# DLRM tower with a two-layer CIN: new assignment of the eight second-layer product groups to Pool, Vector and full-fp32 handling

A Trainium2 kernel in raw Bass, reviewed for correctness before it was run.

## The reference

~~~python
import numpy as np
import jax
import jax.numpy as jnp
def _softmax(x, axis=-1):
    return jax.nn.softmax(x, axis=axis)
def _gelu(x):
    return jax.nn.gelu(x, approximate=True)
def _silu(x):
    return jax.nn.silu(x)
def _sigmoid(x):
    return jax.nn.sigmoid(x)
def _layernorm(x, axis=-1, eps=1e-05):
    m = jnp.mean(x, axis=axis, keepdims=True)
    v = jnp.var(x, axis=axis, keepdims=True)
    return (x - m) / jnp.sqrt(v + eps)
def _scatter_add(tgt, idx, src, axis=0):
    return tgt.at[idx].add(src)
def _segment_sum(src, seg, n):
    return jax.ops.segment_sum(src, seg, n)
kernel_name = 'mk_dlrm_tower_d1_rec_r8_902fcd'
def setup_inputs(seed: int=0):
    np.random.seed(seed)
    _w = jnp.asarray
    def _rec_inputs():
        import jax
        import jax.numpy as jnp
        _tk = jax.random.key(seed)
        dense_ctx = jax.random.normal(jax.random.fold_in(_tk, 190), (1024, 16), jnp.float32)
        ids = jnp.stack([jax.random.randint(jax.random.fold_in(_tk, 200 + f), (1024,), 0, v, jnp.int32) for f, v in enumerate([125000, 125000, 125000, 1250, 1000, 1000, 1250, 12500, 1250, 125000, 1000, 125000, 1000, 12500, 1250, 12500, 12500, 1250, 1250, 125000, 125000, 12500, 12500, 1250, 1000, 1000, 12500, 1250, 1250, 1000, 1000, 1250])], axis=1)
        tbl_0 = 0.05 * jax.random.normal(jax.random.fold_in(_tk, 500 + 0), (125000, 32), jnp.float32)
        tbl_1 = 0.05 * jax.random.normal(jax.random.fold_in(_tk, 500 + 1), (125000, 32), jnp.float32)
        tbl_2 = 0.05 * jax.random.normal(jax.random.fold_in(_tk, 500 + 2), (125000, 32), jnp.float32)
        tbl_3 = 0.05 * jax.random.normal(jax.random.fold_in(_tk, 500 + 3), (1250, 32), jnp.float32)
        tbl_4 = 0.05 * jax.random.normal(jax.random.fold_in(_tk, 500 + 4), (1000, 32), jnp.float32)
        tbl_5 = 0.05 * jax.random.normal(jax.random.fold_in(_tk, 500 + 5), (1000, 32), jnp.float32)
        tbl_6 = 0.05 * jax.random.normal(jax.random.fold_in(_tk, 500 + 6), (1250, 32), jnp.float32)
        tbl_7 = 0.05 * jax.random.normal(jax.random.fold_in(_tk, 500 + 7), (12500, 32), jnp.float32)
        tbl_8 = 0.05 * jax.random.normal(jax.random.fold_in(_tk, 500 + 8), (1250, 32), jnp.float32)
        tbl_9 = 0.05 * jax.random.normal(jax.random.fold_in(_tk, 500 + 9), (125000, 32), jnp.float32)
        tbl_10 = 0.05 * jax.random.normal(jax.random.fold_in(_tk, 500 + 10), (1000, 32), jnp.float32)
        tbl_11 = 0.05 * jax.random.normal(jax.random.fold_in(_tk, 500 + 11), (125000, 32), jnp.float32)
        tbl_12 = 0.05 * jax.random.normal(jax.random.fold_in(_tk, 500 + 12), (1000, 32), jnp.float32)
        tbl_13 = 0.05 * jax.random.normal(jax.random.fold_in(_tk, 500 + 13), (12500, 32), jnp.float32)
        tbl_14 = 0.05 * jax.random.normal(jax.random.fold_in(_tk, 500 + 14), (1250, 32), jnp.float32)
        tbl_15 = 0.05 * jax.random.normal(jax.random.fold_in(_tk, 500 + 15), (12500, 32), jnp.float32)
        tbl_16 = 0.05 * jax.random.normal(jax.random.fold_in(_tk, 500 + 16), (12500, 32), jnp.float32)
        tbl_17 = 0.05 * jax.random.normal(jax.random.fold_in(_tk, 500 + 17), (1250, 32), jnp.float32)
        tbl_18 = 0.05 * jax.random.normal(jax.random.fold_in(_tk, 500 + 18), (1250, 32), jnp.float32)
        tbl_19 = 0.05 * jax.random.normal(jax.random.fold_in(_tk, 500 + 19), (125000, 32), jnp.float32)
        tbl_20 = 0.05 * jax.random.normal(jax.random.fold_in(_tk, 500 + 20), (125000, 32), jnp.float32)
        tbl_21 = 0.05 * jax.random.normal(jax.random.fold_in(_tk, 500 + 21), (12500, 32), jnp.float32)
        tbl_22 = 0.05 * jax.random.normal(jax.random.fold_in(_tk, 500 + 22), (12500, 32), jnp.float32)
        tbl_23 = 0.05 * jax.random.normal(jax.random.fold_in(_tk, 500 + 23), (1250, 32), jnp.float32)
        tbl_24 = 0.05 * jax.random.normal(jax.random.fold_in(_tk, 500 + 24), (1000, 32), jnp.float32)
        tbl_25 = 0.05 * jax.random.normal(jax.random.fold_in(_tk, 500 + 25), (1000, 32), jnp.float32)
        tbl_26 = 0.05 * jax.random.normal(jax.random.fold_in(_tk, 500 + 26), (12500, 32), jnp.float32)
        tbl_27 = 0.05 * jax.random.normal(jax.random.fold_in(_tk, 500 + 27), (1250, 32), jnp.float32)
        tbl_28 = 0.05 * jax.random.normal(jax.random.fold_in(_tk, 500 + 28), (1250, 32), jnp.float32)
        tbl_29 = 0.05 * jax.random.normal(jax.random.fold_in(_tk, 500 + 29), (1000, 32), jnp.float32)
        tbl_30 = 0.05 * jax.random.normal(jax.random.fold_in(_tk, 500 + 30), (1000, 32), jnp.float32)
        tbl_31 = 0.05 * jax.random.normal(jax.random.fold_in(_tk, 500 + 31), (1250, 32), jnp.float32)
        _rk = jax.random.fold_in(_tk, 7)
        W_top1 = 0.0606339 * jax.random.normal(jax.random.fold_in(_tk, 801), (272, 512), jnp.float32)
        W_top2 = 0.0441942 * jax.random.normal(jax.random.fold_in(_tk, 802), (512, 256), jnp.float32)
        W_top3 = 0.0625 * jax.random.normal(jax.random.fold_in(_tk, 803), (256, 1), jnp.float32)
        b_top1 = jnp.zeros((512,), jnp.float32)
        b_top2 = jnp.zeros((256,), jnp.float32)
        return (dense_ctx, ids, tbl_0, tbl_1, tbl_2, tbl_3, tbl_4, tbl_5, tbl_6, tbl_7, tbl_8, tbl_9, tbl_10, tbl_11, tbl_12, tbl_13, tbl_14, tbl_15, tbl_16, tbl_17, tbl_18, tbl_19, tbl_20, tbl_21, tbl_22, tbl_23, tbl_24, tbl_25, tbl_26, tbl_27, tbl_28, tbl_29, tbl_30, tbl_31, W_top1, b_top1, W_top2, b_top2, W_top3)
    dense_ctx, ids, tbl_0, tbl_1, tbl_2, tbl_3, tbl_4, tbl_5, tbl_6, tbl_7, tbl_8, tbl_9, tbl_10, tbl_11, tbl_12, tbl_13, tbl_14, tbl_15, tbl_16, tbl_17, tbl_18, tbl_19, tbl_20, tbl_21, tbl_22, tbl_23, tbl_24, tbl_25, tbl_26, tbl_27, tbl_28, tbl_29, tbl_30, tbl_31, W_top1, b_top1, W_top2, b_top2, W_top3 = _rec_inputs()
    def _L0_rec_setup():
        import jax, jax.numpy as jnp
        import numpy as np
        B, F, D = (512, 32, 32)
        LAYER_SIZE = [128, 128]
        def _cin_forward(inputs, filters):
            x0 = inputs
            prev = inputs
            outs = []
            for W in filters:
                z = jnp.einsum('bhd,bmd->bhmd', x0, prev)
                b, h, m, d = z.shape
                z = z.reshape(b, h * m, d)
                cur = jnp.einsum('bpd,pn->bnd', z, W[0])
                cur = jax.nn.relu(cur)
                prev = cur
                outs.append(cur)
            result = jnp.concatenate(outs, axis=1)
            return jnp.sum(result, axis=-1)
        key = jax.random.key(seed)
        k1, k2, k3 = jax.random.split(key, 3)
        inputs = jax.random.normal(k1, (B, F, D), dtype=jnp.float32)
        field_nums = [F] + LAYER_SIZE
        filter_0 = jax.random.normal(k2, (1, field_nums[0] * field_nums[0], field_nums[1]), dtype=jnp.float32) * 0.05
        filter_1 = jax.random.normal(k3, (1, field_nums[0] * field_nums[1], field_nums[2]), dtype=jnp.float32) * 0.05
        return {'inputs': inputs, 'filter_0': filter_0, 'filter_1': filter_1}
    _L0_rec_all = _L0_rec_setup()
    _L0_rec_in = {k: v for k, v in _L0_rec_all.items() if k in ('filter_0', 'filter_1')}
    del _L0_rec_all
    return {'dense_ctx': dense_ctx, 'ids': ids, 'tbl_0': tbl_0, 'tbl_1': tbl_1, 'tbl_2': tbl_2, 'tbl_3': tbl_3, 'tbl_4': tbl_4, 'tbl_5': tbl_5, 'tbl_6': tbl_6, 'tbl_7': tbl_7, 'tbl_8': tbl_8, 'tbl_9': tbl_9, 'tbl_10': tbl_10, 'tbl_11': tbl_11, 'tbl_12': tbl_12, 'tbl_13': tbl_13, 'tbl_14': tbl_14, 'tbl_15': tbl_15, 'tbl_16': tbl_16, 'tbl_17': tbl_17, 'tbl_18': tbl_18, 'tbl_19': tbl_19, 'tbl_20': tbl_20, 'tbl_21': tbl_21, 'tbl_22': tbl_22, 'tbl_23': tbl_23, 'tbl_24': tbl_24, 'tbl_25': tbl_25, 'tbl_26': tbl_26, 'tbl_27': tbl_27, 'tbl_28': tbl_28, 'tbl_29': tbl_29, 'tbl_30': tbl_30, 'tbl_31': tbl_31, 'W_top1': W_top1, 'b_top1': b_top1, 'W_top2': W_top2, 'b_top2': b_top2, 'W_top3': W_top3, 'L0_rec_filter_0': _L0_rec_in['filter_0'], 'L0_rec_filter_1': _L0_rec_in['filter_1']}
def reference(dense_ctx, ids, tbl_0, tbl_1, tbl_2, tbl_3, tbl_4, tbl_5, tbl_6, tbl_7, tbl_8, tbl_9, tbl_10, tbl_11, tbl_12, tbl_13, tbl_14, tbl_15, tbl_16, tbl_17, tbl_18, tbl_19, tbl_20, tbl_21, tbl_22, tbl_23, tbl_24, tbl_25, tbl_26, tbl_27, tbl_28, tbl_29, tbl_30, tbl_31, W_top1, b_top1, W_top2, b_top2, W_top3, L0_rec_filter_0, L0_rec_filter_1):
    import jax
    import jax.numpy as jnp
    def _L0_rec_ref(inputs, filter_0, filter_1):
        import jax, jax.numpy as jnp
        import numpy as np
        B, F, D = (512, 32, 32)
        LAYER_SIZE = [128, 128]
        def _cin_forward(inputs, filters):
            x0 = inputs
            prev = inputs
            outs = []
            for W in filters:
                z = jnp.einsum('bhd,bmd->bhmd', x0, prev)
                b, h, m, d = z.shape
                z = z.reshape(b, h * m, d)
                cur = jnp.einsum('bpd,pn->bnd', z, W[0])
                cur = jax.nn.relu(cur)
                prev = cur
                outs.append(cur)
            result = jnp.concatenate(outs, axis=1)
            return jnp.sum(result, axis=-1)
        return _cin_forward(inputs, (filter_0, filter_1))
    e = jnp.stack([tbl_0[ids[:, 0]], tbl_1[ids[:, 1]], tbl_2[ids[:, 2]], tbl_3[ids[:, 3]], tbl_4[ids[:, 4]], tbl_5[ids[:, 5]], tbl_6[ids[:, 6]], tbl_7[ids[:, 7]], tbl_8[ids[:, 8]], tbl_9[ids[:, 9]], tbl_10[ids[:, 10]], tbl_11[ids[:, 11]], tbl_12[ids[:, 12]], tbl_13[ids[:, 13]], tbl_14[ids[:, 14]], tbl_15[ids[:, 15]], tbl_16[ids[:, 16]], tbl_17[ids[:, 17]], tbl_18[ids[:, 18]], tbl_19[ids[:, 19]], tbl_20[ids[:, 20]], tbl_21[ids[:, 21]], tbl_22[ids[:, 22]], tbl_23[ids[:, 23]], tbl_24[ids[:, 24]], tbl_25[ids[:, 25]], tbl_26[ids[:, 26]], tbl_27[ids[:, 27]], tbl_28[ids[:, 28]], tbl_29[ids[:, 29]], tbl_30[ids[:, 30]], tbl_31[ids[:, 31]]], axis=1)
    z = _L0_rec_ref(e, L0_rec_filter_0, L0_rec_filter_1)
    z = z.reshape(z.shape[0], -1)
    h = jnp.concatenate([z, dense_ctx], axis=1)
    h = jnp.maximum(h @ W_top1 + b_top1, 0.0)
    h = jnp.maximum(h @ W_top2 + b_top2, 0.0)
    y = h @ W_top3
    return y
_drawn_inputs = setup_inputs
def setup_inputs(seed=0):
    import zlib
    import numpy as np
    out = dict(_drawn_inputs(seed))
    spreads = {'b_top1': (0.0, 0.434), 'b_top2': (0.0, 0.427)}
    factors = {'tbl_0': 6.035,
     'tbl_1': 5.982,
     'tbl_2': 6.174,
     'tbl_3': 6.432,
     'tbl_4': 6.187,
     'tbl_5': 6.234,
     'tbl_6': 6.238,
     'tbl_7': 6.036,
     'tbl_8': 6.042,
     'tbl_9': 5.811,
     'tbl_10': 5.89,
     'tbl_11': 6.028,
     'tbl_12': 5.803,
     'tbl_13': 5.606,
     'tbl_14': 5.826,
     'tbl_15': 5.834,
     'tbl_16': 6.425,
     'tbl_17': 6.16,
     'tbl_18': 5.868,
     'tbl_19': 6.179,
     'tbl_20': 6.073,
     'tbl_21': 5.839,
     'tbl_22': 6.203,
     'tbl_23': 6.153,
     'tbl_24': 6.484,
     'tbl_25': 6.02,
     'tbl_26': 5.805,
     'tbl_27': 6.062,
     'tbl_28': 6.336,
     'tbl_29': 6.013,
     'tbl_30': 6.137,
     'tbl_31': 5.783,
     'L0_rec_filter_1': 8.0}
    for name, (base, spread) in spreads.items():
        noise = np.random.default_rng([zlib.crc32(name.encode()), seed]).standard_normal(out[name].shape)
        drawn = base * np.exp(spread * noise) if base else spread * noise
        out[name] = jnp.asarray(drawn.astype(out[name].dtype))
    for name, factor in factors.items():
        out[name] = (out[name] * factor).astype(out[name].dtype)
    return out
~~~

## The kernel before

This version passed the check below.

~~~python
from contextlib import ExitStack
import concourse.bass as bass
from concourse import mybir
F32 = mybir.dt.float32
F32R = mybir.dt.float32r
BF16 = mybir.dt.bfloat16
I32 = mybir.dt.int32
U32 = mybir.dt.uint32
ALU = mybir.AluOpType
ACT = mybir.ActivationFunctionType
AX = mybir.AxisListType
P = 128
FIELDS = 32
DIM = 32
BATCH = 1024
N1 = 128
N2 = 128
COLS = 512
B_TILE = COLS // DIM
TILES = BATCH // B_TILE
BLOCKS = BATCH // P
T_BLOCK = TILES // BLOCKS
PARTS = 3
XROWS = PARTS * FIELDS
H_CHUNK = 4
M_CHUNK = P // H_CHUNK
GROUPS = FIELDS // H_CHUNK
MG = N1 // M_CHUNK
GCOLS = MG * COLS
SHIFTS = FIELDS // 2 // H_CHUNK
HALF = FIELDS // 2
KINDS = "PVPFPPFP"
LEAD = {"P": 5, "V": 5, "F": 2}
FULL = [g for g in range(GROUPS) if KINDS[g] == "F"]
SPLIT = [g for g in range(GROUPS) if KINDS[g] != "F"]
ON_POOL = [g for g in range(GROUPS) if KINDS[g] == "P"]
ON_DVE = [g for g in range(GROUPS) if KINDS[g] == "V"]
Z_RING = 3
HI_RING = 4
LO_RING = 3
MAKES = [[((s + LEAD[kind]) // GROUPS, g) for kind in "FVP" for g in range(GROUPS)
          if KINDS[g] == kind and (s + LEAD[kind]) % GROUPS == g] for s in range(GROUPS)]
ORDER = [made for step in MAKES for made in step]
AHEAD_OF = {g: ahead for ahead, g in ORDER}
FIRST = [g for ahead, g in ORDER if ahead]
LAST = [g for ahead, g in ORDER if not ahead]
assert [g for _, g in ORDER if g in SPLIT] == sorted(SPLIT, key=lambda g: (AHEAD_OF[g], g))
TOP1 = 512
TOP2 = 256
CTX = 16
def ring_slot(parity, g, size):
    return (len(SPLIT) * parity + SPLIT.index(g)) % size
def slot_before(parity, g, size):
    at = len(SPLIT) * parity + SPLIT.index(g)
    back = next(n for n in range(1, 2 * len(SPLIT) + 1) if (at - n) % (2 * len(SPLIT)) % size == at % size)
    r = SPLIT.index(g) - back
    return -(r // len(SPLIT)), SPLIT[r % len(SPLIT)]
def build_dlrm(nc, ctx_t, ids, tables, w_top1, b_top1, w_top2, b_top2, w_top3, filt0, filt0_t, filt1, selectors, out):
    es = ExitStack()
    with es:
        def sb(name, shape, dt):
            return es.enter_context(nc.sbuf_tensor(name, shape, dt))
        def sem(name):
            return es.enter_context(nc.semaphore(name))
        ids_sb = sb("ids_sb", [P, BLOCKS, FIELDS], I32)
        idx_now = sb("idx_now", [P, FIELDS], I32)
        emb = sb("emb", [P, FIELDS, DIM], F32)
        emb_t = sb("emb_t", [P, DIM, 32], F32)
        parts = sb("parts", [P, PARTS, 2, DIM, B_TILE], BF16)
        xs = sb("xs", [XROWS, 2 * T_BLOCK * COLS], BF16)
        sel = sb("sel", [XROWS, 14, P], BF16)
        rep = sb("rep", [P, COLS], F32)
        z1 = sb("z1", [P, MG, COLS], F32)
        z1_half = sb("z1_half", [3 * 32, COLS], F32)
        half_hl = sb("half_hl", [3 * 32, COLS], F32R)
        w0_lhh = sb("w0_lhh", [3 * 32, N1], F32R)
        w0 = sb("w0", [P, SHIFTS + 1, N1], F32)
        w1_hi = sb("w1_hi", [P, GROUPS, MG, N2], F32R)
        w1_lo = sb("w1_lo", [P, GROUPS, MG, N2], F32R)
        w1_full = sb("w1_full", [P, len(FULL), MG, N2], F32)
        prev = sb("prev", [P, 2, MG, COLS], F32)
        z = sb("z", [P, Z_RING + 1, GCOLS], F32)
        z_hi = sb("z_hi", [P, HI_RING, GCOLS], F32R)
        z_lo = sb("z_lo", [P, LO_RING, GCOLS], F32R)
        cur2 = sb("cur2", [P, DIM, B_TILE], F32)
        sums = sb("sums", [P, 2, BATCH], F32)
        bias1 = sb("bias1", [P, TOP1 // P], F32)
        bias2 = sb("bias2", [P, TOP2 // P], F32)
        w3 = sb("w3", [P, TOP2 // P], F32)
        w0_t = z[:, Z_RING, 0:(SHIFTS + 1) * N1].rearrange("p (s n) -> p s n", n=N1)
        t1_w = z[:, 0, 0:2 * TOP1].rearrange("p (k n) -> p k n", k=2)
        t1_wc = z[0:CTX, 0, 2 * TOP1:3 * TOP1]
        t2_w = z[:, 1, 0:4 * TOP2].rearrange("p (k n) -> p k n", k=4)
        ctx_sb = z[0:CTX, 1, 4 * TOP2:4 * TOP2 + BATCH]
        emb_tiles = emb_t[:].rearrange("p d (s b) -> p s d b", s=2)
        y = emb_t[0:1, :, :].rearrange("p d b -> p (d b)")
        ps = es.enter_context(nc.psum_tensor("ps", [P, 8, COLS], F32))
        X_BANK, S_BANK, ACC1, ACC2 = 0, 2, 4, 6
        ids_in = sem("ids_in")
        w0_in = sem("w0_in")
        w1_in = sem("w1_in")
        sel_in = sem("sel_in")
        small_in = sem("small_in")
        tower_in = sem("tower_in")
        idx_ready = sem("idx_ready")
        gathered = sem("gathered")
        emb_taken = sem("emb_taken")
        part_ready = sem("part_ready")
        rest_ready = sem("rest_ready")
        parts_ready = sem("parts_ready")
        xs_first = sem("xs_first")
        xs_ready = sem("xs_ready")
        sel_ready = sem("sel_ready")
        w0_ready = sem("w0_ready")
        w1_hi_ready = sem("w1_hi_ready")
        w1_lo_ready = sem("w1_lo_ready")
        s_ready = sem("s_ready")
        rep_ready = sem("rep_ready")
        z1_ready = sem("z1_ready")
        half_hi = sem("half_hi")
        half_lo = sem("half_lo")
        w0_hi = sem("w0_hi")
        w0_lo = sem("w0_lo")
        l1_done = sem("l1_done")
        relu1_done = sem("relu1_done")
        sum1_done = sem("sum1_done")
        turned = [sem(f"turned_{x}") for x in ("even", "odd")]
        x_ready = sem("x_ready")
        z_ready = sem("z_ready")
        hi_ready = sem("hi_ready")
        lo_pool = sem("lo_pool")
        lo_dve = sem("lo_dve")
        mm_done = sem("mm_done")
        acc2_free = sem("acc2_free")
        cur2_free = sem("cur2_free")
        t_mm = sem("t_mm")
        t_act = sem("t_act")
        y_out = sem("y_out")
        TURN_DMAS = 2 * (MG - 1)
        XS_DMAS = 4 * PARTS
        def spread_to(k):
            return 16 * XS_DMAS * k + 16 * (XS_DMAS - PARTS)
        def groups_to(t, g):
            return GROUPS * t + (g + 1)
        def made_to(t, g):
            if isinstance(t, int) and t == 0 and AHEAD_OF[g]:
                return FIRST.index(g) + 1
            if isinstance(t, int) and t == TILES - 1 and not AHEAD_OF[g]:
                return len(FIRST) + GROUPS * t + LAST.index(g) + 1
            return GROUPS * (t - AHEAD_OF[g]) + (len(FIRST) + ORDER.index((AHEAD_OF[g], g)) + 1)
        def rank(kind, t, g):
            return len(kind) * t + (kind.index(g) + 1)
        def z_slot(parity, g):
            return Z_RING if g in FULL else ring_slot(parity, g, Z_RING)
        def x_bank(t, g):
            order = FIRST.index(g) if isinstance(t, int) and t == 0 and AHEAD_OF[g] else (
                len(FIRST) + LAST.index(g) if isinstance(t, int) and t == TILES - 1 and not AHEAD_OF[g] else
                len(FIRST) + ORDER.index((AHEAD_OF[g], g)))
            return X_BANK + order % 2
        def reused(t, g, size):
            return not (isinstance(t, int) and slot_before(t % 2, g, size)[0] > t)
        def makes(t, parity, s):
            return [(t + ahead, g, parity ^ ahead) for ahead, g in MAKES[s]
                    if not (ahead and isinstance(t, int) and t == TILES - 1)]
        def at_start(t):
            return isinstance(t, int) and t == 0
        def every_tile(eng, tile):
            tile(0, 0, True)
            with eng.Fori(0, (TILES - 4) // 2) as i:
                tile(2 * i + 1, 1, True)
                tile(2 * i + 2, 0, True)
            tile(TILES - 3, 1, True)
            tile(TILES - 2, 0, False)
            tile(TILES - 1, 1, False)
        def every_tile_by_block(eng, tile):
            tile(0, 0, True)
            with eng.Fori(0, BLOCKS - 1) as k:
                tile(T_BLOCK * k + 1, 1, True)
                tile(T_BLOCK * k + 2, 0, True, k + 1)
                with eng.Fori(0, 3) as i:
                    tile(T_BLOCK * k + 2 * i + 3, 1, True)
                    tile(T_BLOCK * k + 2 * i + 4, 0, True)
            with eng.Fori(0, 2) as i:
                tile(TILES - T_BLOCK + 2 * i + 1, 1, True)
                tile(TILES - T_BLOCK + 2 * i + 2, 0, True)
            tile(TILES - 3, 1, True)
            tile(TILES - 2, 0, False)
            tile(TILES - 1, 1, False)
        block = es.enter_context(nc.Block())
        @block.sync
        def _(sp):
            sp.dma_start(ids_sb[:], ids.rearrange("(k p) f -> p k f", p=P)).then_inc(ids_in, 16)
            sp.dma_start(z[0:XROWS, 2, 0:14 * P], selectors).then_inc(sel_in, 16)
            sp.dma_start(w0[:], filt0).then_inc(w0_in, 16)
            sp.dma_start(w0_t, filt0_t).then_inc(w0_in, 16)
            sp.dma_start(z[:, 0:2, :], filt1.rearrange("p (r c) -> p r c", r=2)).then_inc(w1_in, 16)
            for n, g in enumerate(FULL):
                sp.dma_start(w1_full[:, n, :, :].rearrange("p m n -> p (m n)"),
                             filt1[:, g * MG * N2:(g + 1) * MG * N2]).then_inc(small_in, 16)
            with nc.allow_non_contiguous_dma(reason="a few hundred bias and weight elements"):
                sp.dma_start(bias1[:], b_top1.rearrange("(c p) -> p c", p=P)).then_inc(small_in, 16)
                sp.dma_start(bias2[:], b_top2.rearrange("(c p) -> p c", p=P)).then_inc(small_in, 16)
                sp.dma_start(w3[:], w_top3.rearrange("(c p) o -> p (c o)", p=P)).then_inc(small_in, 16)
            def value(x):
                return x if isinstance(x, int) else sp.snap(x)
            def spread_parts(k):
                ready = value(k + 1)
                places = [value((k % 2) * (T_BLOCK * COLS) + q * 2 * COLS) for q in range(4)]
                sp.wait_ge(parts_ready, ready)
                for q, at in enumerate(places):
                    for part in range(PARTS):
                        sp.dma_start(xs[part * FIELDS:(part + 1) * FIELDS, bass.ds(at, 2 * COLS)],
                                     parts[q * 32:(q + 1) * 32, part, :, :, :].rearrange("p s d b -> p (s d b)")
                                     ).then_inc(xs_first if isinstance(k, int) and q == 0 else xs_ready, 16)
            def turn_prev(t, parity):
                ready = value(t + 1)
                sp.wait_ge(relu1_done, ready)
                for turn in range(1, MG):
                    cut = P - turn * M_CHUNK
                    sp.dma_start(prev[0:cut, parity, turn, :],
                                 prev[turn * M_CHUNK:P, parity, 0, :]).then_inc(turned[parity], 16)
                    sp.dma_start(prev[cut:P, parity, turn, :],
                                 prev[0:turn * M_CHUNK, parity, 0, :]).then_inc(turned[parity], 16)
            spread_parts(0)
            turn_prev(0, 0)
            turn_prev(1, 1)
            def tile(t, parity, more, block=None):
                if not at_start(t) and not (isinstance(t, int) and t == TILES - 1):
                    turn_prev(t + 1, 1 - parity)
                if block is not None:
                    spread_parts(block)
            every_tile_by_block(sp, tile)
            for g in SPLIT[-3:-1]:
                if g in ON_POOL:
                    sp.wait_ge(lo_pool, rank(ON_POOL, TILES - 1, g))
                else:
                    sp.wait_ge(lo_dve, rank(ON_DVE, TILES - 1, g))
            sp.dma_start(t1_w, w_top1[0:2 * P, :].rearrange("(k p) n -> p k n", p=P)).then_inc(tower_in, 16)
            sp.dma_start(t1_wc, w_top1[2 * P:2 * P + CTX, :]).then_inc(tower_in, 16)
            sp.dma_start(ctx_sb, ctx_t).then_inc(tower_in, 16)
            sp.dma_start(t2_w, w_top2.rearrange("(k p) n -> p k n", p=P)).then_inc(tower_in, 16)
            sp.wait_ge(t_act, 14)
            sp.dma_start(out.rearrange("b o -> o b"), y).then_inc(y_out, 16)
            sp.wait_ge(y_out, 16)
        @block.gpsimd
        def _(pool):
            def gather(k, fields, idx):
                for f in fields:
                    nc.gpsimd.indirect_dma_start(
                        emb[:, f, :], None, tables[f],
                        bass.IndirectOffsetOnAxis(idx[:, f:f + 1].bitcast(U32), 0)).then_inc(gathered, 16)
            pool.wait_ge(ids_in, 16)
            gather(0, range(FIELDS), ids_sb[:, 0, :])
            nc.gpsimd.tensor_copy(idx_now[:], ids_sb[:, 1, :]).then_inc(idx_ready, 1)
            pool.wait_ge(idx_ready, 1)
            pool.wait_ge(emb_taken, 1)
            gather(1, range(29), idx_now)
            def low_part(t, g, parity):
                if g not in ON_POOL:
                    return
                pool.wait_ge(hi_ready, rank(SPLIT, t, g))
                back, used = slot_before(parity, g, LO_RING)
                if reused(t, g, LO_RING):
                    pool.wait_ge(mm_done, groups_to(t - back, used))
                nc.gpsimd.tensor_tensor(z_lo[:, ring_slot(parity, g, LO_RING), :], z[:, z_slot(parity, g), :],
                                        z_hi[:, ring_slot(parity, g, HI_RING), :].bitcast(F32),
                                        ALU.subtract).then_inc(lo_pool, 1)
            for g in FIRST:
                low_part(0, g, 0)
            def tile(t, parity, k=None, fields=()):
                left = list(fields)
                for s in range(GROUPS):
                    for made in makes(t, parity, s):
                        low_part(*made)
                        if left and made[1] in ON_POOL:
                            gather(k, [left.pop(0)], idx_now)
                if left:
                    gather(k, left, idx_now)
            shares = [5, 5, 5, 5, 5, 4, 3, 0]
            by_tile = [range(sum(shares[:n]), sum(shares[:n + 1])) for n in range(T_BLOCK)]
            def half_before(k):
                for n in range(2):
                    tile(T_BLOCK * k + n + 1, (n + 1) % 2, k + 1, by_tile[6 + n])
            def half_after(k, more):
                if more:
                    pool.wait_ge(gathered, 16 * FIELDS * (k + 2))
                    nc.gpsimd.tensor_copy(idx_now[:], ids_sb[:, bass.ds(k + 2, 1), :].rearrange(
                        "p o f -> p (o f)")).then_inc(idx_ready, 1)
                    pool.wait_ge(idx_ready, k + 2)
                    pool.wait_ge(emb_taken, k + 2)
                for n in range(6):
                    tile(T_BLOCK * k + n + 3, (n + 1) % 2, k + 2, by_tile[n] if more else ())
            tile(0, 0)
            with pool.Fori(0, BLOCKS - 2) as k:
                half_before(k)
                half_after(k, True)
            half_before(BLOCKS - 2)
            half_after(BLOCKS - 2, False)
            with pool.Fori(0, (T_BLOCK - 2) // 2) as i:
                tile(TILES - T_BLOCK + 2 * i + 1, 1)
                tile(TILES - T_BLOCK + 2 * i + 2, 0)
            tile(TILES - 1, 1)
        @block.scalar
        def _(act):
            act.wait_ge(sel_in, 16)
            nc.scalar.activation(sel[:].rearrange("p k n -> p (k n)"), z[0:XROWS, 2, 0:14 * P],
                                 ACT.Copy).then_inc(sel_ready, 1)
            act.wait_ge(w0_ready, 1)
            nc.scalar.activation(w0_lhh[:], w0[0:96, SHIFTS, :], ACT.Copy).then_inc(w0_hi, 1)
            act.wait_ge(w1_in, 16)
            nc.scalar.activation(w1_hi[:].rearrange("p (r g) m n -> p r (g m n)", r=2), z[:, 0:2, :],
                                 ACT.Copy).then_inc(w1_hi_ready, 1)
            act.wait_ge(w1_hi_ready, 1)
            act.sem_inc(acc2_free, 2)
            def take_rep(t, first=False):
                act.wait_ge(s_ready, 4 * t + 1)
                if not first:
                    act.wait_ge(z1_ready, 3 * t)
                nc.scalar.activation(rep[:], ps[:, S_BANK, :], ACT.Copy).then_inc(rep_ready, 1)
            def relu1(t, parity, first=False):
                act.wait_ge(l1_done, t + 1)
                if not first:
                    act.wait_ge(z_ready, made_to(t - 2, LAST[-1]))
                    act.wait_ge(turned[parity], 16 * TURN_DMAS * (t // 2))
                    act.wait_ge(sum1_done, t - 1)
                nc.scalar.activation(prev[:, parity, 0, :], ps[:, ACC1 + parity, :], ACT.Relu).then_inc(relu1_done, 1)
            def relu2(t, parity):
                act.wait_ge(mm_done, GROUPS * (t + 1))
                act.wait_ge(cur2_free, t + 1)
                nc.scalar.activation(cur2[:].rearrange("p d b -> p (d b)"), ps[:, ACC2 + parity, :],
                                     ACT.Relu).then_inc(acc2_free, 1)
            def high_part(t, g, parity):
                if g not in SPLIT:
                    return
                act.wait_ge(z_ready, made_to(t, g))
                back, used = slot_before(parity, g, HI_RING)
                if reused(t, g, HI_RING):
                    act.wait_ge(mm_done, groups_to(t - back, used))
                nc.scalar.activation(z_hi[:, ring_slot(parity, g, HI_RING), :], z[:, z_slot(parity, g), :],
                                     ACT.Copy).then_inc(hi_ready, 1)
            def high_half(t, first=False):
                act.wait_ge(z1_ready, 3 * t + 3)
                if not first:
                    act.wait_ge(l1_done, t)
                nc.scalar.activation(half_hl[:], z1_half[:], ACT.Copy).then_inc(half_hi, 1)
            def cast_part(k, part):
                if part == 0:
                    act.wait_ge(emb_taken, k + 1)
                    if not isinstance(k, int):
                        act.wait_ge(xs_ready, spread_to(k - 1))
                else:
                    act.wait_ge(rest_ready, 2 * k + part)
                nc.scalar.activation(parts[:, part, :, :, :], emb_tiles, ACT.Copy).then_inc(
                    parts_ready if part == PARTS - 1 else part_ready, 1)
            for part in range(PARTS):
                cast_part(0, part)
            for t in range(2):
                take_rep(t, t == 0)
                high_half(t, t == 0)
                relu1(t, t, True)
            for g in FIRST:
                high_part(0, g, 0)
            def tile(t, parity, more, block=None):
                for s in range(GROUPS):
                    if block is not None and s in (3, 5, 7):
                        cast_part(block, s // 2 - 1)
                    if s == 0 and not at_start(t) and not (isinstance(t, int) and t == TILES - 1):
                        relu1(t + 1, 1 - parity)
                    if more and s == 0:
                        take_rep(t + 2)
                    if s == 1 and not at_start(t):
                        relu2(t - 1, 1 - parity)
                    for made in makes(t, parity, s):
                        high_part(*made)
                    if more and s == 4:
                        high_half(t + 2)
            every_tile_by_block(act, tile)
            relu2(TILES - 1, 1)
            act.wait_ge(small_in, 16 * (3 + len(FULL)))
            act.wait_ge(mm_done, GROUPS * TILES)
            for half in range(2):
                for o in range(4):
                    act.wait_ge(t_mm, 4 * half + o + 1)
                    nc.scalar.activation(z[:, 2 + half, o * COLS:(o + 1) * COLS], ps[:, 4 * half + o, :],
                                         ACT.Relu, bias=bias1[:, o:o + 1]).then_inc(t_act, 1)
            for half in range(2):
                for o in range(2):
                    act.wait_ge(t_mm, 8 + 2 * half + o + 1)
                    nc.scalar.activation(z1[:, 2 * half + o, :], ps[:, 2 * half + o, :],
                                         ACT.Relu, bias=bias2[:, o:o + 1]).then_inc(t_act, 1)
            for half in range(2):
                act.wait_ge(t_mm, 12 + half + 1)
                nc.scalar.activation(y[0:1, half * COLS:(half + 1) * COLS], ps[0:1, 4 + half, :],
                                     ACT.Copy).then_inc(t_act, 1)
        @block.vector
        def _(dve):
            def take_emb(k):
                dve.wait_ge(gathered, 16 * FIELDS * (k + 1))
                if not isinstance(k, int):
                    dve.wait_ge(parts_ready, k)
                nc.vector.transpose(emb_t[:], emb[:].rearrange("p h d -> p d h")).then_inc(emb_taken, 1)
            def take_rest(k, part):
                dve.wait_ge(part_ready, 2 * k + part + 1)
                nc.vector.tensor_tensor(emb_tiles, emb_tiles, parts[:, part, :, :, :],
                                        ALU.subtract).then_inc(rest_ready, 1)
            def z1_part(t, n, first=False):
                dve.wait_ge(s_ready, 4 * t + 2 + n)
                if n == 0:
                    dve.wait_ge(rep_ready, t + 1)
                    if not first:
                        dve.wait_ge(l1_done, t)
                if n < 2:
                    nc.vector.tensor_tensor(z1[:, 2 * n:2 * n + 2, :], ps[:, S_BANK:S_BANK + 2, :],
                                            rep[:, None, :].to_broadcast([P, 2, COLS]), ALU.mult).then_inc(z1_ready, 1)
                else:
                    nc.vector.tensor_tensor(z1_half[:], ps[0:96, S_BANK, :], rep[0:96, :],
                                            ALU.mult).then_inc(z1_ready, 1)
            def sum1(t, parity):
                dve.wait_ge(relu1_done, t + 1)
                nc.vector.tensor_reduce(sums[:, 0, bass.ds(B_TILE * t, B_TILE)],
                                        prev[:, parity, 0, :].rearrange("p (d b) -> p b d", d=DIM),
                                        AX.X, ALU.add).then_inc(sum1_done, 1)
            def sum2(t):
                dve.wait_ge(acc2_free, t + 3)
                nc.vector.tensor_reduce(sums[:, 1, bass.ds(B_TILE * t, B_TILE)],
                                        cur2[:].rearrange("p d b -> p b d"), AX.X, ALU.add).then_inc(cur2_free, 1)
            def product(t, g, parity):
                dve.wait_ge(x_ready, made_to(t, g))
                if g == FIRST[0]:
                    dve.wait_ge(turned[parity], 16 * TURN_DMAS * (t // 2 + 1))
                if g in FULL:
                    n = FULL.index(g) - 1
                    if n >= 0 or not at_start(t):
                        dve.wait_ge(mm_done, groups_to(t, FULL[n]) if n >= 0 else groups_to(t - 1, FULL[n]))
                elif reused(t, g, Z_RING):
                    back, used = slot_before(parity, g, Z_RING)
                    if used in ON_POOL:
                        dve.wait_ge(lo_pool, rank(ON_POOL, t - back, used))
                    else:
                        dve.wait_ge(lo_dve, rank(ON_DVE, t - back, used))
                nc.vector.tensor_tensor(z[:, z_slot(parity, g), :].rearrange("p (m c) -> p m c", m=MG),
                                        ps[:, x_bank(t, g), None, :].to_broadcast([P, MG, COLS]),
                                        prev[:, parity, :, :], ALU.mult).then_inc(z_ready, 1)
            def low_part(t, g, parity):
                if g not in ON_DVE:
                    return
                dve.wait_ge(hi_ready, rank(SPLIT, t, g))
                back, used = slot_before(parity, g, LO_RING)
                if reused(t, g, LO_RING):
                    dve.wait_ge(mm_done, groups_to(t - back, used))
                nc.vector.tensor_tensor(z_lo[:, ring_slot(parity, g, LO_RING), :], z[:, z_slot(parity, g), :],
                                        z_hi[:, ring_slot(parity, g, HI_RING), :].bitcast(F32),
                                        ALU.subtract).then_inc(lo_dve, 1)
            def low_half(t):
                dve.wait_ge(half_hi, t + 1)
                nc.vector.tensor_tensor(half_hl[64:96, :], z1_half[64:96, :], half_hl[64:96, :].bitcast(F32),
                                        ALU.subtract).then_inc(half_lo, 1)
            nc.vector.memset(cur2[:], 0.0).then_inc(cur2_free, 1)
            dve.wait_ge(w0_in, 32)
            nc.vector.tensor_tensor(w0[:], w0[:], w0_t, ALU.add).then_inc(w0_ready, 1)
            dve.wait_ge(w0_hi, 1)
            nc.vector.tensor_tensor(w0_lhh[0:32, :], w0[0:32, SHIFTS, :], w0_lhh[0:32, :].bitcast(F32),
                                    ALU.subtract).then_inc(w0_lo, 1)
            dve.wait_ge(w1_hi_ready, 1)
            nc.vector.tensor_tensor(w1_lo[:].rearrange("p (r g) m n -> p r (g m n)", r=2), z[:, 0:2, :],
                                    w1_hi[:].rearrange("p (r g) m n -> p r (g m n)", r=2).bitcast(F32),
                                    ALU.subtract).then_inc(w1_lo_ready, 1)
            dve.wait_ge(w1_lo_ready, 1)
            dve.wait_ge(sel_ready, 1)
            take_emb(0)
            take_rest(0, 0)
            take_rest(0, 1)
            for t in range(2):
                for n in range(3):
                    z1_part(t, n, t == 0)
                low_half(t)
                if t == 0:
                    sum1(0, 0)
            def lows(pending, made):
                for one in pending:
                    low_part(*one)
                return [one for one in made if one[1] in ON_DVE]
            pending = []
            for g in FIRST:
                product(0, g, 0)
                pending = lows(pending, [(0, g, 0)])
            assert not pending
            def tile(t, parity, more, block=None):
                pending = []
                for s in range(GROUPS):
                    if block is not None and s == 2:
                        take_emb(block)
                    if block is not None and s in (4, 6):
                        take_rest(block, s // 2 - 2)
                    if more and 1 <= s <= 3:
                        z1_part(t + 2, s - 1)
                    if s == 2 and not (isinstance(t, int) and t == TILES - 1):
                        sum1(t + 1, 1 - parity)
                    if s == 4 and not at_start(t):
                        sum2(t - 1)
                    made = makes(t, parity, s)
                    for one in made:
                        product(*one)
                    if made:
                        pending = lows(pending, made)
                    if more and s == 6:
                        low_half(t + 2)
                lows(pending, [])
            every_tile_by_block(dve, tile)
            sum2(TILES - 1)
        @block.tensor
        def _(pe):
            def columns(t):
                return xs[:, bass.ds((t % (2 * T_BLOCK)) * COLS, COLS)]
            def spread(bank, form, t):
                return nc.tensor.matmul(ps[:, bank, :], sel[:, form, :], columns(t), start=True, stop=True)
            def l1_piece(t, n, first=False):
                if n == 0:
                    if isinstance(t, int) and t < 2:
                        pe.wait_ge(xs_first, 16 * PARTS)
                    else:
                        pe.wait_ge(xs_ready, spread_to(t // T_BLOCK))
                    if not first:
                        pe.wait_ge(z1_ready, 3 * t)
                    spread(S_BANK, GROUPS, t).then_inc(s_ready, 1)
                elif n == 1:
                    pe.wait_ge(rep_ready, t + 1)
                    spread(S_BANK, GROUPS + 1, t)
                    spread(S_BANK + 1, GROUPS + 2, t).then_inc(s_ready, 1)
                elif n == 2:
                    pe.wait_ge(z1_ready, 3 * t + 1)
                    spread(S_BANK, GROUPS + 3, t)
                    spread(S_BANK + 1, GROUPS + 4, t).then_inc(s_ready, 1)
                else:
                    pe.wait_ge(z1_ready, 3 * t + 2)
                    spread(S_BANK, GROUPS + 5, t).then_inc(s_ready, 1)
            def l1_matmuls(t, parity, n, first=False):
                if n == 0:
                    pe.wait_ge(z1_ready, 3 * t + 2)
                    if not first:
                        pe.wait_ge(relu1_done, t - 1)
                acc = ps[:, ACC1 + parity, :]
                for s in (2 * n, 2 * n + 1):
                    nc.tensor.matmul(acc, w0[:, s, :], z1[:, s, :], start=(s == 0), stop=False)
                if n == 1:
                    pe.wait_ge(half_lo, t + 1)
                    nc.tensor.matmul(acc, w0_lhh[:], half_hl[:], start=False, stop=True).then_inc(l1_done, 1)
            def x_form(t, g, first=False):
                if not first:
                    pe.wait_ge(z_ready, made_to(t, g) - 2)
                spread(x_bank(t, g), g, t).then_inc(x_ready, 1)
            def group(t, g, parity):
                acc = ps[:, ACC2 + parity, :]
                if g in FULL:
                    pe.wait_ge(z_ready, made_to(t, g))
                    for m in range(MG):
                        last = nc.tensor.matmul(acc, w1_full[:, FULL.index(g), m, :],
                                                z[:, Z_RING, m * COLS:(m + 1) * COLS],
                                                start=(g == 0 and m == 0), stop=(g == GROUPS - 1 and m == MG - 1))
                else:
                    hi = z_hi[:, ring_slot(parity, g, HI_RING), :]
                    lo = z_lo[:, ring_slot(parity, g, LO_RING), :]
                    pe.wait_ge(hi_ready, rank(SPLIT, t, g))
                    for m in range(MG):
                        c = slice(m * COLS, (m + 1) * COLS)
                        nc.tensor.matmul(acc, w1_lo[:, g, m, :], hi[:, c], start=(g == 0 and m == 0), stop=False)
                        nc.tensor.matmul(acc, w1_hi[:, g, m, :], hi[:, c], start=False, stop=False)
                    if g in ON_POOL:
                        pe.wait_ge(lo_pool, rank(ON_POOL, t, g))
                    else:
                        pe.wait_ge(lo_dve, rank(ON_DVE, t, g))
                    for m in range(MG):
                        c = slice(m * COLS, (m + 1) * COLS)
                        last = nc.tensor.matmul(acc, w1_hi[:, g, m, :], lo[:, c], start=False,
                                                stop=(g == GROUPS - 1 and m == MG - 1))
                last.then_inc(mm_done, 1)
            pe.wait_ge(sel_ready, 1)
            pe.wait_ge(w0_ready, 1)
            pe.wait_ge(w0_lo, 1)
            for t in range(2):
                for n in range(4):
                    l1_piece(t, n, t == 0)
                l1_matmuls(t, t, 0, True)
                l1_matmuls(t, t, 1, True)
            for n, g in enumerate(FIRST):
                x_form(0, g, n < 2)
            pe.wait_ge(w1_lo_ready, 1)
            pe.wait_ge(small_in, 16 * (3 + len(FULL)))
            def tile(t, parity, more):
                pe.wait_ge(acc2_free, t + 1)
                for g in range(GROUPS):
                    if more and g < 4:
                        l1_piece(t + 2, g)
                    for made in makes(t, parity, g):
                        x_form(made[0], made[1])
                    group(t, g, parity)
                    if more and g in (4, 7):
                        l1_matmuls(t + 2, parity, (g - 4) // 3)
            every_tile(pe, tile)
            pe.wait_ge(tower_in, 64)
            pe.wait_ge(z_ready, GROUPS * TILES)
            for half in range(2):
                c = slice(half * COLS, (half + 1) * COLS)
                pe.wait_ge(cur2_free, TILES - 31 if half == 0 else TILES + 1)
                for o in range(4):
                    n = slice(o * P, (o + 1) * P)
                    acc = ps[:, 4 * half + o, :]
                    nc.tensor.matmul(acc, t1_wc[:, n], ctx_sb[:, c], start=True, stop=False)
                    nc.tensor.matmul(acc, t1_w[:, 0, n], sums[:, 0, c], start=False, stop=False)
                    nc.tensor.matmul(acc, t1_w[:, 1, n], sums[:, 1, c], start=False, stop=True).then_inc(t_mm, 1)
            for half in range(2):
                pe.wait_ge(t_act, 4 * (half + 1))
                for o in range(2):
                    for k in range(4):
                        last = nc.tensor.matmul(ps[:, 2 * half + o, :], t2_w[:, k, o * P:(o + 1) * P],
                                                z[:, 2 + half, k * COLS:(k + 1) * COLS], start=(k == 0), stop=(k == 3))
                    last.then_inc(t_mm, 1)
            for half in range(2):
                pe.wait_ge(t_act, 8 + 2 * (half + 1))
                for k in range(2):
                    last = nc.tensor.matmul(ps[0:1, 4 + half, :], w3[:, k:k + 1], z1[:, 2 * half + k, :],
                                            start=(k == 0), stop=(k == 1))
                last.then_inc(t_mm, 1)
def selector_matrix():
    import numpy as np
    sel = np.zeros((PARTS, FIELDS, 14, P), np.float32)
    for row in range(P):
        j, low = row // 32, row % 32
        for g in range(GROUPS):
            sel[:, H_CHUNK * g + j, g, row] = 1.0
        sel[:, low, GROUPS, row] = 1.0
        for s in range(SHIFTS):
            sel[:, (low + H_CHUNK * s + j) % FIELDS, GROUPS + 1 + s, row] = 1.0
        sel[:, (low + HALF) % FIELDS, GROUPS + 1 + SHIFTS, row] = 1.0
    return sel.reshape(XROWS, 14 * P)
def kernel(**inputs):
    import numpy as np
    import concourse.bacc as bacc
    from concourse.bass_utils import run_bass_kernel_spmd
    a = {name: np.ascontiguousarray(x) for name, x in inputs.items()}
    tables = [a[f"tbl_{f}"] for f in range(FIELDS)]
    w = a["L0_rec_filter_0"].reshape(FIELDS, FIELDS, N1)
    filt0 = np.zeros((P, SHIFTS + 1, N1), np.float32)
    filt0_t = np.zeros((P, SHIFTS + 1, N1), np.float32)
    for s in range(HALF + 1):
        for h in range(FIELDS if s < HALF else HALF):
            for copy in ((s % H_CHUNK,) if s < HALF else range(3)):
                row, chunk = copy * FIELDS + h, s // H_CHUNK
                filt0[row, chunk] = w[h, (h + s) % FIELDS]
                if s:
                    filt0_t[row, chunk] = w[(h + s) % FIELDS, h]
    v = a["L0_rec_filter_1"].reshape(GROUPS, H_CHUNK, MG, M_CHUNK, N2)
    filt1 = np.ascontiguousarray(np.stack([np.stack(
        [v[:, j, (j + turn) % MG] for turn in range(MG)], 1) for j in range(H_CHUNK)]).transpose(0, 3, 1, 2, 4))
    filt1 = filt1.reshape(P, GROUPS * MG * N2)
    arrays = {
        "ctx_t": np.ascontiguousarray(a["dense_ctx"].T), "ids_in_dram": a["ids"],
        "w_top1": a["W_top1"], "b_top1": a["b_top1"], "w_top2": a["W_top2"], "b_top2": a["b_top2"],
        "w_top3": a["W_top3"], "filt0": filt0, "filt0_t": filt0_t, "filt1": filt1,
        "selectors": selector_matrix(),
    }
    for f in range(FIELDS):
        arrays[f"table_{f}"] = tables[f]
    nc = bacc.Bacc("TRN2", target_bir_lowering=False, num_devices=1)
    d = {n: nc.dram_tensor(n, x.shape, mybir.dt.from_np(x.dtype), kind="ExternalInput").ap() for n, x in arrays.items()}
    out = nc.dram_tensor("y_dram", (BATCH, 1), F32, kind="ExternalOutput").ap()
    build_dlrm(nc, d["ctx_t"], d["ids_in_dram"], [d[f"table_{f}"] for f in range(FIELDS)], d["w_top1"], d["b_top1"],
               d["w_top2"], d["b_top2"], d["w_top3"], d["filt0"], d["filt0_t"], d["filt1"], d["selectors"], out)
    r = run_bass_kernel_spmd(nc, [arrays], core_ids=[0])
    return r.results[0]["y_dram"]
~~~

## The change

The kernel gathers 32 embedding fields, runs two CIN layers tile by tile over five hand-synchronised engines, and finishes with a three-layer tower. In the second layer each of eight groups is either multiplied in full fp32 or split into high and low fp32r parts, with the low part computed by Pool or by the Vector engine. The change leaves one full-fp32 group (3), splits group 6 on Pool and moves the low part of group 5 to the Vector engine. This should take slow fp32 matmuls off the tensor engine, and the schedules, ring slots and wait counts are all derived from `KINDS`.

~~~diff
--- before.py
+++ after.py
@@ -28,9 +28,9 @@
 MG = N1 // M_CHUNK
 GCOLS = MG * COLS
 SHIFTS = FIELDS // 2 // H_CHUNK
 HALF = FIELDS // 2
-KINDS = "PVPFPPFP"
+KINDS = "PVPFPVPP"
 LEAD = {"P": 5, "V": 5, "F": 2}
 FULL = [g for g in range(GROUPS) if KINDS[g] == "F"]
 SPLIT = [g for g in range(GROUPS) if KINDS[g] != "F"]
 ON_POOL = [g for g in range(GROUPS) if KINDS[g] == "P"]
~~~

## The check

The check is the build for the chip, then a run in the instruction-level simulator with its race detector on. The run must end, and the outputs must be finite and agree with the reference within bounds. The ways it can end:

A. it passes
B. a data race: two accesses to the same memory (SBUF, PSUM or DRAM) that nothing orders, a PSUM bank conflict among them
C. a semaphore race: a wait that different increments can meet, or an increment or clear that is not ordered with a wait and can change what the wait sees
D. deadlock or hang: instructions wait on each other for ever, whether the build finds the cycle, the simulator stops, or the run times out
E. NaN or inf turns up in an output or on the way
F. wrong values: finite, but they differ from the reference by more than the check allows
G. a read of memory that was never written or still holds another tile's data, or an access out of bounds
H. the build refuses the kernel: no space, an operand or instruction that the hardware rules do not allow, or a check of the builder such as low-precision accumulation
I. the chip stops the program with an error

## The review, before the run

**New constants.** `FULL=[3]`, `SPLIT=[0,1,2,4,5,6,7]`, `ON_POOL=[0,2,4,6,7]`, `ON_DVE=[1,5]`. `ORDER` is 5,3,6,7 of tile t, then 0,1,2,4 of t+1. `FIRST=[0,1,2,4]` and `LAST=[5,3,6,7]`. The builder's assert on `ORDER` holds, and `assert not pending` holds because group 4 is on Pool.

**Rings.** `SPLIT` grows from 6 to 7, so two tiles hold 14 positions, a multiple of neither 3 nor 4. `slot_before` searches the 14-cycle, so it still finds the true previous user. At even parity, z group 0 follows group 6 of t-1, group 1 follows group 7, and group 2 follows group 5. The `z`, `z_hi` and `z_lo` waits inside the tile loop are therefore right.

**Counts.** `hi_ready` rises in the order 0,1,2,4,5,6,7, `lo_pool` in 0,2,4,6,7 and `lo_dve` in 1,5. All three match `rank`. `z_ready` gains 8 per tile, 512 in total. `x_bank` still alternates. `small_in` reaches 64 and the wait asks for 16*(3+1).

**`prev` reuse.** `made_to(t - 2, LAST[-1])` now names group 7, the last product of that tile. Safe.

**Single full slot.** `FULL[-1]` is 3, so `product` waits for group 3 of t-1. Safe.

**Deadlock.**
- `product(t,5)` needs `lo_dve` of (t,1), which the Vector engine issued in tile t-1.
- `low_part(t,5)` at s=1 needs `mm_done` of (t,1), and the tensor engine reaches that needing only `product(t,5)` from s=0.
- The tightest case is the wrap to even parity. ACT holds (t+1,0) until group (t,6) and (t+1,1) until group (t,7). The tensor engine needs only products (t+1,0) and (t+1,1) to get there, and the Vector engine issues both before it waits on `hi_ready` of (t+1,1).
- `high_half` follows group (t,7), and the tensor engine waits for `half_lo` only after that group.

No cycle was found.

**Tower loads over the z ring (least trust).** `t1_w` aliases `z[:, 0]`, while `t2_w` and `ctx_sb` alias `z[:, 1]`. SP guards them with `for g in SPLIT[-3:-1]:`, which assumes that these two groups are the last users of slots 0 and 1 in tile 63 (parity 1).

- Before: groups 4 and 5 sat at positions 9 and 10, slots 0 and 1. Group 7 had slot 2. Correct.
- After: `SPLIT[-3:-1]` is [5,6]. Group 5 is position 11, slot 2. Group 6 is position 12, slot 0. Group 7 is position 13, slot 1.

SP now waits for `lo_dve` 2*63+2 = 128 and `lo_pool` 5*63+4 = 319. Group 7's low part brings `lo_pool` to 320, and nothing on SP waits for that.

Slot 1 in tile 63 is written by `product(63,7)`, read by ACT's `high_part(63,7)` and read by Pool's `low_part(63,7)`. The `ctx_sb` DMA writes `z[0:16,1,1024:2048]` and the `t2_w` DMA writes `z[:,1,0:1024]`. Both fall inside the 2048 columns group 7 uses. Neither 128 nor 319 implies that any of those three group-7 accesses has finished.

The timing overlaps too. Pool starts low part 7 only after low part 6, the event that releases SP. The Trainium skill's GPSIMD page measures a 2048-element fp32 two-input op at about 4.5 µs, long enough for these DMAs to land during it. Even if the values survived, no ordering edge exists.

**Rest of the tower.** ACT writes `z[:, 2]` and `z[:, 3]` after `mm_done` 512. Safe. The tensor engine reads the weights after `tower_in` 64, which orders it against the DMAs but does not order group 7 against them.

**Build and numerics.** `w1_full` shrinks, so space is not at risk. Splitting group 6 uses the same hi/lo scheme as the other groups.

Chances: A 3%, B 90%, C 1%, D 2%, E 0.5%, F 2%, G 0.5%, H 0.5%, I 0.5%.

Forecast: B.

## The result

The version failed with a data race.

~~~text
RaceCondition: Single-core race (core 0)
WRITE(z) without proper synchronization with prior op READ(z) which is Activation instruction #730, but this WRITE is only synchronized with Activation instructions through #729. The current op is SDMA packets on HWDGE queue of SP (qSPDynamicHW) engines 0,1,2,3,4,5,6,7,8,9,10,11,12,13,14,15 (#491 on engine 0).
Prior Instruction I-1837 : ACT Activation wait:S[mm_done]>=507 out=[dt.float32r@z_hi_set+2048:[[8192, 128], [1, 2048]]] in=[dt.float32@z_set+2048:[[8192, 128], [1, 2048]], 0, 1, 0] func=ActivationFunctionType.Copy  update:S[hi_ready]++1
Current Instruction I-280 :  SP DMACopy out=[dt.float32@z_set+3072:[[8192, 16], [1, 1024]]] in=[dt.float32@ctx_t_set:[[1024, 16], [1, 1024]]] queue=qSPDynamicHW mode=Copy oob_is_err=True cce_op=AluOpType.bypass single_packet=False ant_dge_precooked=True  update:S[tower_in]+=16
~~~

## The repair

A later version passed the same check. Against the failing version:

~~~diff
--- before.py
+++ after.py
@@ -29,7 +29,7 @@
 GCOLS = MG * COLS
 SHIFTS = FIELDS // 2 // H_CHUNK
 HALF = FIELDS // 2
-KINDS = "PVPFPVPP"
+KINDS = "PVPFPPFP"
 LEAD = {"P": 5, "V": 5, "F": 2}
 FULL = [g for g in range(GROUPS) if KINDS[g] == "F"]
 SPLIT = [g for g in range(GROUPS) if KINDS[g] != "F"]
@@ -55,6 +55,8 @@
     back = next(n for n in range(1, 2 * len(SPLIT) + 1) if (at - n) % (2 * len(SPLIT)) % size == at % size)
     r = SPLIT.index(g) - back
     return -(r // len(SPLIT)), SPLIT[r % len(SPLIT)]
+LAST_IN = sorted((max(g for g in SPLIT if ring_slot((TILES - 1) % 2, g, Z_RING) == n), n) for n in range(Z_RING))
+T1_SLOT, T2_SLOT, H_SLOT = (n for _, n in LAST_IN)
 def build_dlrm(nc, ctx_t, ids, tables, w_top1, b_top1, w_top2, b_top2, w_top3, filt0, filt0_t, filt1, selectors, out):
     es = ExitStack()
     with es:
@@ -88,10 +90,11 @@
         bias2 = sb("bias2", [P, TOP2 // P], F32)
         w3 = sb("w3", [P, TOP2 // P], F32)
         w0_t = z[:, Z_RING, 0:(SHIFTS + 1) * N1].rearrange("p (s n) -> p s n", n=N1)
-        t1_w = z[:, 0, 0:2 * TOP1].rearrange("p (k n) -> p k n", k=2)
-        t1_wc = z[0:CTX, 0, 2 * TOP1:3 * TOP1]
-        t2_w = z[:, 1, 0:4 * TOP2].rearrange("p (k n) -> p k n", k=4)
-        ctx_sb = z[0:CTX, 1, 4 * TOP2:4 * TOP2 + BATCH]
+        t1_w = z[:, T1_SLOT, 0:2 * TOP1].rearrange("p (k n) -> p k n", k=2)
+        t1_wc = z[0:CTX, T1_SLOT, 2 * TOP1:3 * TOP1]
+        t2_w = z[:, T2_SLOT, 0:4 * TOP2].rearrange("p (k n) -> p k n", k=4)
+        ctx_sb = z[0:CTX, T2_SLOT, 4 * TOP2:4 * TOP2 + BATCH]
+        hidden = [z[:, H_SLOT, :], z[:, Z_RING, :]]
         emb_tiles = emb_t[:].rearrange("p d (s b) -> p s d b", s=2)
         y = emb_t[0:1, :, :].rearrange("p d b -> p (d b)")
         ps = es.enter_context(nc.psum_tensor("ps", [P, 8, COLS], F32))
@@ -230,7 +233,7 @@
                 if block is not None:
                     spread_parts(block)
             every_tile_by_block(sp, tile)
-            for g in SPLIT[-3:-1]:
+            for g, _ in LAST_IN[:2]:
                 if g in ON_POOL:
                     sp.wait_ge(lo_pool, rank(ON_POOL, TILES - 1, g))
                 else:
@@ -381,7 +384,7 @@
             for half in range(2):
                 for o in range(4):
                     act.wait_ge(t_mm, 4 * half + o + 1)
-                    nc.scalar.activation(z[:, 2 + half, o * COLS:(o + 1) * COLS], ps[:, 4 * half + o, :],
+                    nc.scalar.activation(hidden[half][:, o * COLS:(o + 1) * COLS], ps[:, 4 * half + o, :],
                                          ACT.Relu, bias=bias1[:, o:o + 1]).then_inc(t_act, 1)
             for half in range(2):
                 for o in range(2):
@@ -613,7 +616,7 @@
                 for o in range(2):
                     for k in range(4):
                         last = nc.tensor.matmul(ps[:, 2 * half + o, :], t2_w[:, k, o * P:(o + 1) * P],
-                                                z[:, 2 + half, k * COLS:(k + 1) * COLS], start=(k == 0), stop=(k == 3))
+                                                hidden[half][:, k * COLS:(k + 1) * COLS], start=(k == 0), stop=(k == 3))
                     last.then_inc(t_mm, 1)
             for half in range(2):
                 pe.wait_ge(t_act, 8 + 2 * (half + 1))
~~~

## Which parts matter

Each of these was run through the same check:

- only the part of the repair at lines 32 to 32 (from `KINDS = "PVPFPVPP"`) of the failing version: passed the check
- only the part of the repair at lines 58 to 58 (from `def build_dlrm(nc, ctx_t, ids, tables, w_top1, b_top1, w_top2, b_top2,`) of the failing version: failed with a data race, as before

## Why

The faulty line is one the change did not touch: `for g in SPLIT[-3:-1]:` on the sync engine. Together with the fixed placement of the tower operands, it assumes which groups use ring slots 0 and 1 last. `t1_w` and `t1_wc` lie in `z[:, 0]`; `t2_w` and `ctx_sb` lie in `z[:, 1]`.

With `KINDS = "PVPFPPFP"`, `SPLIT` is [0,1,2,4,5,7]. In tile 63 (parity 1) the ring positions are 6 to 11. Group 4 is at 9 (slot 0), group 5 at 10 (slot 1) and group 7 at 11 (slot 2). `SPLIT[-3:-1]` is [4,5], exactly the last users of slots 0 and 1.

With `KINDS = "PVPFPVPP"`, `SPLIT` has seven entries and the positions in tile 63 are 7 to 13. Seven is not a multiple of 3, so the slots rotate. Group 5 is at 11 (slot 2), group 6 at 12 (slot 0) and group 7 at 13 (slot 1). The slice is now [5,6]. SP waits for `lo_dve` 128 and `lo_pool` 5*63+4 = 319, and nothing on SP waits for group 7.

The message matches number for number.
- Instruction I-1837 reads `z_set+2048`, which is slot 1 since `GCOLS` is 2048. It writes `z_hi_set+2048`, which is slot 13 % 4 = 1 of the high ring.
- Its wait `S[mm_done]>=507` comes from `slot_before`: position 13 - 4 = 9 is group 2, and 8*63+3 = 507. So this is `high_part(63, 7)`.
- I-280 writes 16 partitions by 1024 columns at `z_set+3072`, the second half of slot 1: the `ctx_sb` load.
- In tile 63 ACT issues `high_part(63, 6)` at s=1 and `high_part(63, 7)` at s=2, with nothing between. SP's wait for 319 covers Pool's low part 6, which itself waited on `hi_ready` for group 6. That explains "only synchronized with Activation instructions through #729", with #730 left unordered.

By the same arithmetic, Pool's read of slot 1 in `low_part(63, 7)`, the write by `product(63, 7)` and the later `t2_w` load are unordered too. The tool names one pair only, so this is not run.

The runs decide which repair lines matter. Restoring `KINDS` alone passed; it gives back the earlier kernel. The `LAST_IN` and `T1_SLOT` definitions alone failed as before, as they must, since nothing reads them. With the restored `KINDS`, `LAST_IN` is [(4,0),(5,1),(7,2)], so the tower slots stay 0, 1 and 2 and the waits stay on groups 4 and 5. In the repaired kernel the remaining lines therefore change nothing and did not produce the pass.

Restoring `KINDS` removes a real missing order rather than silencing the check, but it gives up the new assignment and makes the positional assumption true again. The `LAST_IN` lines remove the assumption itself. With the failing `KINDS` they give [(5,2),(6,0),(7,1)]: `t1_w` in slot 2, `t2_w` and `ctx_sb` in slot 0, and the first half of the hidden layer in slot 1, written only after `mm_done` 512. The existing waits on groups 5 and 6 would then be the right ones. That combination is not run.

A small repair that would keep the new assignment is to loop over `SPLIT[-2:]`, groups 6 and 7. SP would then wait for `lo_pool` 320, which follows ACT's and Pool's reads of group 7. It is not run and still depends on position.

Not settled: whether the new `KINDS` passes the rest of the check once this race is gone, since no passing run used it and no values were shown.

## On a chip

The same harm is possible on a chip: the load can replace part of group 7's product with context or weight values before ACT or Pool has read it, giving wrong numbers without an error. The missing order rests on the code. The Trainium skill's architecture overview says that engines run in parallel and are ordered only by semaphores; whether the overlap is hit in practice depends on timing that nothing shown measures.

## The review in hindsight

The review was right. The step that decided it was recomputing what a literal slice means under the new constants: "After: `SPLIT[-3:-1]` is [5,6]. Group 5 is position 11, slot 2. Group 6 is position 12, slot 0. Group 7 is position 13, slot 1." It then turned the wait into numbers, 128 and 319 against the 320 that group 7 needs.

It listed the ACT read of `high_part(63,7)` among the unordered accesses and named the `ctx_sb` range `z[0:16,1,1024:2048]`; that is the pair the tool reported. Its timing argument leaned on Pool's read, whereas the tool named ACT's. The conclusion did not depend on that, because the review also said that no ordering edge exists.

## What to carry to other kernels

When a change alters the length of a list that feeds a ring, recompute every line that picks ring users by position, such as a slice of the last few entries or a fixed slot number. Here the waits derived by `slot_before` followed the change, and the hand-placed one at the end did not. Check the case where the count per trip stops being a multiple of the ring size, and work out the slots for the last trip when its buffers are reused for something else.
